# A change to a kernel

A Trainium2 kernel in Tile. Each change is traced through the code before it is run; then its result is given, and at the end why.

## The kernel

This version passes the check below. Parts that the changes do not touch are left out, as marked.

~~~python
from contextlib import ExitStack, nullcontext
import concourse.bass as bass
import concourse.tile as tile
from concourse import mybir
from concourse.bass import IndirectOffsetOnAxis, ds
from concourse.masks import make_identity
from concourse._compat import with_exitstack
F32 = mybir.dt.float32
BF16 = mybir.dt.bfloat16
I32 = mybir.dt.int32
U32 = mybir.dt.uint32
AF = mybir.ActivationFunctionType
OP = mybir.AluOpType
AX = mybir.AxisListType
PSUM = bass.MemoryType.PSUM
DRAM = bass.MemoryType.DRAM
# ... lines 17 to 23 stand in the diff
GS = 4
# ... lines 25 to 31 stand in the diff
def kernel_body(
    ctx: ExitStack,
    tc: tile.TileContext,
    x: bass.AP,
    dst: bass.AP,
    edge: bass.AP,
    u: bass.AP,
# ... lines 39 to 49 left out
):
    nc = tc.nc
    N, D = x.shape
    E, EF = edge.shape
    GF = u.shape[1]
    HID = w1.shape[1]
    NE = gate_w.shape[1]
    NT = N // P
    EJ = E // P
    EP = P * RR
    DC = D // 128
    HC = HID // 128
    FF = 512
    FC = FF // 128
    W2O = DC * FF
    B1O = W2O + FC * D
    WROW = B1O + FC
    NB = (2 * N - NE) // SB + NE
    DR = D + 2
# ... lines 69 to 76 stand in the diff
    x1_d = dram.tile([N, D], F32, name="x1_d")
    xg_d = dram.tile([NE * N, DR], F32, name="xg_d")
    y_d = dram.tile([2 * N, D], F32, name="y_d")
    def halves(o, i):
        return [(o[a:z], i[a:z]) for a, z in ((0, PA), (PA, P))]
    const = ctx.enter_context(tc.tile_pool(name="const", bufs=1))
    row_i = const.tile([128, 128], F32, name="row_i")
    nc.gpsimd.iota(row_i, pattern=[[1, 128]], base=0, channel_multiplier=0,
                   allow_small_or_imprecise_dtypes=True)
    part_i = const.tile([128, 1], F32, name="part_i")
    nc.gpsimd.iota(part_i, pattern=[[0, 1]], base=0, channel_multiplier=1,
                   allow_small_or_imprecise_dtypes=True)
    ident = const.tile([128, 128], F32, name="ident")
    make_identity(nc, ident)
    ones = const.tile([128, 128], F32, name="ones")
# ... lines 92 to 100 left out
    before = const.tile([128, 128], F32, name="before")
    eps_t = const.tile([P, 1], F32, name="eps_t")
    nc.vector.memset(eps_t, EPS)
    meta = ctx.enter_context(tc.tile_pool(name="meta", bufs=1))
# ... lines 105 to 109 left out
    next_i = meta.tile([P, NT], I32, name="next_i")
    cnt_f = meta.tile([P, NT], F32, name="cnt_f")
    stat = meta.tile([P, 2, NT], F32, name="stat")
    gap = meta.tile([1, 1], F32, name="gap")
    M = meta.tile([P, NT + 1, NE], F32, name="M")
    wgt = ctx.enter_context(tc.tile_pool(name="wgt", bufs=1))
    w1x = wgt.tile([128, DC, HID], F32, name="w1x")
    w1a = wgt.tile([EF, 3, HID], F32, name="w1a")
    w2s = wgt.tile([128, HC, D], F32, name="w2s")
    b1c = wgt.tile([128, HC], F32, name="b1c")
    c1 = wgt.tile([128, HC], F32, name="c1")
    u0 = wgt.tile([GF, 1], F32, name="u0")
    gws = wgt.tile([128, DC, NE], F32, name="gws")
    gbs = wgt.tile([P, NE], F32, name="gbs")
    b2b = wgt.tile([P, D], F32, name="b2b")
    fill = wgt.tile([128, DR], F32, name="fill")
    edges = ExitStack()
    di_p = edges.enter_context(tc.tile_pool(name="di_p", bufs=1))
    keep = [di_p.tile([P, RR, j], F32, name="keep%d" % c) for c, j in enumerate(JR)]
    bar = [di_p.tile([P, RR, j], F32, name="bar%d" % c) for c, j in enumerate(JR)]
    kall = di_p.tile([P, len(JR), RR], F32, name="kall")
    rawp = edges.enter_context(tc.tile_pool(name="raw", bufs=2))
    chunks = []
# ... lines 133 to 137 left out
    def load_edges(i):
        c, s, n = chunks[i]
        e0, J = REG[c]
        raw = rawp.tile([P, RR, JS, EF], F32, name="raw")
        src = edge[e0:e0 + EP * J].rearrange("(p r j) f -> p r j f", p=P, j=J)
        for o, i_ in halves(raw[:, :, :n], src[:, :, s:s + n]):
            nc.sync.dma_start(o.rearrange("p r j f -> p r (j f)"), i_.rearrange("p r j f -> p r (j f)"))
        raws[i] = raw
    rwp = edges.enter_context(tc.tile_pool(name="rw", bufs=2))
    ix = edges.enter_context(tc.tile_pool(name="ix", bufs=1))
    chp = edges.enter_context(tc.tile_pool(name="ch", bufs=1))
    eps = edges.enter_context(tc.tile_pool(name="eps", bufs=1, space=PSUM))
    mlp = ExitStack()
    ld = mlp.enter_context(tc.tile_pool(name="ld", bufs=2))
    ga = mlp.enter_context(tc.tile_pool(name="ga", bufs=4))
    wk = mlp.enter_context(tc.tile_pool(name="wk", bufs=2))
    htp = mlp.enter_context(tc.tile_pool(name="ht", bufs=HC + 1))
    gtp = mlp.enter_context(tc.tile_pool(name="gt", bufs=2))
    sm = mlp.enter_context(tc.tile_pool(name="sm", bufs=2))
    xrp = mlp.enter_context(tc.tile_pool(name="xr", bufs=1))
    pTp = mlp.enter_context(tc.tile_pool(name="pT", bufs=2, space=PSUM))
    pHp = mlp.enter_context(tc.tile_pool(name="pH", bufs=2, space=PSUM))
    pOp = mlp.enter_context(tc.tile_pool(name="pO", bufs=2, space=PSUM))
    pGp = mlp.enter_context(tc.tile_pool(name="pG", bufs=1, space=PSUM))
# ... lines 162 to 170 stand in the diff
        src = bass.AP(tensor=dst.tensor, offset=dst.offset + e0, ap=[[L, P], [1, L + 1]])
        if c == 0:
            nc.vector.memset(di[:, L:], N)
            nc.scalar.dma_start(di[0:P - 1], src[0:P - 1])
# ... lines 175 to 181 stand in the diff
        k3, b3 = (t[c].rearrange("p r j -> p (r j)") for t in (keep, bar))
        nc.vector.tensor_tensor(k3, di[:, 0:L], di[:, 1:L + 1], op=OP.is_equal)
# ... lines 184 to 217 stand in the diff
            for j in reversed(range(n)):
                x_j, su, mx = raw[:, :, j, :], rw[:, :, j, 0:EF], rw[:, :, j, EF:]
                if prev is None:
                    nc.scalar.copy(su, x_j)
                    nc.scalar.copy(mx, x_j)
                    prev = x_j, x_j
# ... lines 224 to 309 stand in the diff
        nc.tensor.matmul(ps_b, ones[:100, :P], dsx.rearrange("p q k -> p (q k)"), start=True, stop=True)
        nc.scalar.copy(b1r, ps_b)
    nhalf = ix.tile([P, NT], F32, name="nhalf")
    acc1 = ix.tile([P, NT], F32, name="acc1")
    acc2 = ix.tile([P, NT], F32, name="acc2")
    blk_f = ix.tile([P, NT], F32, name="blk_f")
    blk_i = ix.tile([P, NT], I32, name="blk_i")
    rp = ix.tile([P, NT + 1], F32, name="rp")
    sh = ix.tile([P, P], F32, name="sh")
    wrap = ix.tile([P, P], F32, name="wrap")
    def more_constants():
        nc.vector.tensor_scalar(nhalf, node_i, -0.5, None, op0=OP.add)
        nc.vector.memset(rp[:, NT:], float(E))
        nc.vector.tensor_scalar(sh, row_i[:P, :P], 1.0, part_i[:P], op0=OP.add, op1=OP.is_equal)
        nc.vector.tensor_scalar(wrap, row_i[:P, :P], float(P - 1), None, op0=OP.is_equal)
        nc.vector.tensor_scalar(wrap, wrap, ident[:P, 0:1], None, op0=OP.mult)
        nc.vector.tensor_scalar(before, row_i, part_i, None, op0=OP.is_gt)
# ... lines 327 to 335 stand in the diff
    def take_blocks(a, z):
        cols = slice(a, z)
# ... lines 338 to 345 stand in the diff
    def find_edge(t):
# ... lines 347 to 371 stand in the diff
        nc.vector.memset(J, float(JR[0]))
        nc.vector.memset(q0, 0.0)
        for k in range(1, c + 1):
            nc.vector.tensor_scalar(m, f, float(REG[k - 1][0]), None, op0=OP.is_lt)
            for t, d in ((e0, REG[k][0] - REG[k - 1][0]), (J, JR[k] - JR[k - 1]), (q0, EP)):
                nc.vector.scalar_tensor_tensor(t, m, float(d), t, op0=OP.mult, op1=OP.add)
        q, q_i, rj = tmp("q"), tmp("q_i", I32), tmp("rj")
# ... lines 379 to 383 left out
        nc.vector.tensor_copy(q, q_i)
        nc.vector.tensor_scalar(q, q, 1.0, None, op0=OP.add)
        nc.vector.tensor_mul(m, q, J)
        nc.vector.tensor_add(m, m, e0)
        nc.vector.scalar_tensor_tensor(cross[:, cols], end, nf, m, op0=OP.mult, op1=OP.is_gt)
        nc.vector.tensor_scalar(gate_m[:, cols], cross[:, cols], 2.0, -1.0, op0=OP.mult, op1=OP.add)
        nc.vector.tensor_scalar(gate_m[:, cols], gate_m[:, cols], BIG, None, op0=OP.mult)
# ... lines 391 to 397 stand in the diff
        nc.vector.tensor_sub(m, m, node_i[:, cols])
        nc.vector.scalar_tensor_tensor(first_i[:, cols], m, nf, node_i[:, cols], op0=OP.mult, op1=OP.add)
    def stats(pool, ins, rs, nb, tag):
        n = len(ins)
        mv = pool.tile([P, n, 2], F32, name="mv" + tag)
        for i, a in enumerate(ins):
            bs = pool.tile([P, 6], F32, name="bs" + tag)
# ... lines 405 to 409 left out
    G = [{} for _ in GRP]
    def take_x(g):
        a, z = GRP[g]
        xt = ld.tile([P, GS, D], F32, name="xt", bufs=3)
        nc.sync.dma_start(xt[:, :z - a], x[a * P:z * P].rearrange("(i p) d -> p i d", p=P))
        G[g]["xt"] = xt
    def stats_x(g, half):
        a, z = GRP[g]
        n, xt = z - a, G[g]["xt"]
        if half == 0:
            G[g]["mv"] = sm.tile([P, GS, 2], F32, name="mva")
        for i in range(n)[half * 2:half * 2 + 2]:
# ... lines 422 to 430 stand in the diff
        G[g]["nb"], G[g]["rs1"] = nb, rs1 = sm.tile([P, GS], F32, name="nba"), sm.tile([P, GS], F32, name="rs1")
        nc.vector.reciprocal(rs[:, :n], rs[:, :n])
        nc.vector.scalar_tensor_tensor(nb[:, :n], mv[:, :n, 0], -1.0, rs[:, :n], op0=OP.mult, op1=OP.mult)
        nc.vector.tensor_scalar(rs1[:, :n], rs[:, :n], 1.0, None, op0=OP.add)
    def norm_x(g):
        n = GRP[g][1] - GRP[g][0]
        G[g]["xn"] = xn = wk.tile([P, GS, D], F32, name="xn", bufs=1)
        for i in range(n):
            nc.scalar.activation(xn[:, i, :], G[g]["xt"][:, i, :], AF.Identity, scale=G[g]["rs"][:, i:i + 1],
                                 bias=G[g]["nb"][:, i:i + 1])
    def keep_x(g):
        n = GRP[g][1] - GRP[g][0]
        xt = G[g]["xt"]
        for i in range(n):
            nc.scalar.activation(xt[:, i, :], xt[:, i, :], AF.Identity, scale=G[g]["rs1"][:, i:i + 1],
                                 bias=G[g]["nb"][:, i:i + 1])
        nc.gpsimd.tensor_tensor(xt[:, :n], xt[:, :n], b2b[:, None, :].to_broadcast([P, n, D]), op=OP.add)
    def take_edges(c, g, i):
        t = GRP[g][0] + i
        if i == 0:
            G[g]["at"] = ld.tile([P, GS, 2 * EF], F32, name="at")
            G[g]["a3"] = wk.tile([P, GS, EF], F32, name="a3")
            G[g]["cg"] = []
        G[g]["cg"].append(ga.tile([P, 2 * EF], F32, name="cg"))
# ... lines 455 to 471 left out
            G[g]["inT"] = wk.tile([128, DC + 3, GS * P], F32, name="inT")
        rows_k = 128 if k < DC else EF
        pT = pTp.tile([128, GS * P], F32, name="pT")
# ... lines 475 to 481 left out
    def hidden(g, m):
        n = GRP[g][1] - GRP[g][0]
        inT = G[g]["inT"]
# ... lines 485 to 495 left out
    def output(g, i):
        pO = pOp.tile([P, D], F32, name="pO")
        for m in range(HC):
            nc.tensor.matmul(pO, G[g]["hT"][m][:, i * P:(i + 1) * P], w2s[:, m, :], start=(m == 0), stop=(m == HC - 1))
        G[g].setdefault("pO", []).append(pO)
    def residual(g, i):
        xt = G[g]["xt"]
        nc.vector.tensor_add(xt[:, i, :], G[g]["pO"][i], xt[:, i, :])
        if i == 0:
            G[g]["mvb"] = sm.tile([P, GS, 2], F32, name="mvb")
# ... lines 506 to 516 stand in the diff
        a, z = GRP[g]
        G[g]["xr"] = xr = xrp.tile([P, GS, 2, DR], F32, name="xr")
        for i in range(z - a):
# ... lines 520 to 539 stand in the diff
        G[g]["V8"], G[g]["I8"] = V8, I8 = gtp.tile([P, GS, 8], F32, name="V8"), gtp.tile([P, GS, 8], U32, name="I8")
        nc.vector.tensor_tensor(lg[:, :n], G[g]["pL"][:, :n * NE].rearrange("p (i e) -> p i e", e=NE),
                                gbs[:, None, :].to_broadcast([P, n, NE]), op=OP.add)
        for i in range(n):
            nc.vector.max(V8[:, i, :], lg[:, i, :])
            nc.vector.max_index(I8[:, i, :], V8[:, i, :], lg[:, i, :])
# ... lines 546 to 548 left out
    def rank(g):
        a, z = GRP[g]
        n, m0 = z - a, NT - z
        i2 = gtp.tile([P, GS, 2], F32, name="i2")
        nc.vector.tensor_copy(i2[:, :n], G[g]["I8"][:, :n, 0:2])
        G[g]["mk"] = mk = gtp.tile([P, GS, 2, NE], F32, name="mk")
        nc.vector.tensor_tensor(mk[:, :n], i2[:, :n, :, None].to_broadcast([P, n, 2, NE]),
                                row_i[:P, None, None, 0:NE].to_broadcast([P, n, 2, NE]), op=OP.is_equal)
        mm = gtp.tile([P, GS, NE], F32, name="mm")
# ... lines 558 to 564 stand in the diff
    def place(g):
        a, z = GRP[g]
        n, xr, mk, dv = z - a, G[g]["xr"], G[g]["mk"], G[g]["dv"]
        rk = gtp.tile([P, GS, NE], F32, name="rk")
        nc.vector.tensor_tensor(rk[:, :n], G[g]["pR"][:, :n * NE].rearrange("p (i e) -> p i e", e=NE),
                                erow[:, None, :].to_broadcast([P, n, NE]), op=OP.add)
# ... lines 571 to 581 left out
    def send(g, i):
        for k in range(2):
# ... lines 584 to 587 left out
            tc.add_to_no_dep_group("rows", d.ins)
            nc.gpsimd.memset(gap, 0.0)
    tasks = []
    def at_slot(T, fn, *a, cost=0.0):
        tasks.append((T, len(tasks), fn, a, cost))
    stream = edge_stream()
# ... lines 594 to 599 stand in the diff
        for m in range(HC):
            at_slot(B + m, hidden, g, m)
        for i in range(n):
            at_slot(B + HC + i, output, g, i)
# ... lines 604 to 740 stand in the diff
            nc.gpsimd.dma_start(xg_d.rearrange("(e n) d -> n e d", n=N)[h * 128:(h + 1) * 128],
                                fill[:, None, :].to_broadcast([128, NE, DR]))
        tasks.sort(key=lambda t: t[:2])
        T, credit = 0, SLOT
        for slot, _, fn, args, cost in tasks:
            while slot > T:
# ... lines 747 to 751 left out
                T, credit = T + 1, min(credit, 0.0) + SLOT
# ... lines 753 to 756 left out
        for _ in stream:
# ... lines 758 to 764 left out
    for t, src in ((gmb, gamma), (btb, beta)):
        nc.scalar.dma_start(t, bass.AP(tensor=src.tensor, offset=src.offset, ap=[[0, P], [1, src.shape[0]]]))
# ... lines 767 to 770 left out
    with tc.tile_pool(name="rt", bufs=1) as rt, tc.tile_pool(name="rps", bufs=1, space=PSUM) as rps:
        pc = rps.tile([NB, NE], F32, name="pc")
        nc.tensor.matmul(pc, ones[:P, :NB], M[:, NT, :], start=True, stop=True)
        cnt = rt.tile([NB, NE], F32, name="cnt_e")
# ... lines 775 to 800 left out
        nc.vector.scalar_tensor_tensor(skip, jc, float(SB), skip, op0=OP.mult, op1=OP.add)
        nc.vector.tensor_scalar(jc, jc, float(SB), q, op0=OP.mult, op1=OP.min)
# ... lines 803 to 808 left out
        ps = rps.tile([128, NB], F32, name="ps")
        nc.tensor.matmul(ps, skip.to_broadcast([NB, 128]), ident[:NB, :NB], start=True, stop=True)
        nc.vector.tensor_copy(seen, ps)
    with tc.tile_pool(name="wp", bufs=3) as wpp, tc.tile_pool(name="xg", bufs=4) as xgp, \
            tc.tile_pool(name="bk", bufs=3) as bk, \
            tc.tile_pool(name="pX", bufs=2, space=PSUM) as pXp, tc.tile_pool(name="pB", bufs=4, space=PSUM) as pBp, \
            tc.tile_pool(name="pY", bufs=2, space=PSUM) as pYp:
# ... lines 816 to 828 left out
            far = xgp.tile([128, 2], F32, name="far")
# ... lines 830 to 867 left out
    with tc.tile_pool(name="yl", bufs=3) as yl, tc.tile_pool(name="ft", bufs=2) as ft, \
            tc.tile_pool(name="fm", bufs=FS + 2) as fm:
        for t0 in range(0, NT, FS):
# ... lines 871 to 905 left out
    wpack = _np.concatenate([by_partition(ew1), by_partition(ew2), by_partition(eb1[:, :, None])], axis=2)
    wpack = wpack.reshape(-1, wpack.shape[2])
# ... lines 908 to 923 left out
~~~

## The check

Each version is built for the chip and then run in the instruction-level simulator with its race detector on. The run must end, and the outputs must be finite and agree with the reference within bounds. A version can fail by a data race, a semaphore race, a deadlock, NaN or inf, wrong values, a read of memory that it has not written, or a refusal by the build. The simulator fills memory that was never written with NaN and refuses most reads of bytes that still belong to an earlier tile. Tile gives a tile its slot at its first write; tiles of one tag take their slots in the order in which the code first writes them, while other ready work may be reordered; a deadlock over slots is found when the kernel is built.

## Change 1, to the kernel above

~~~diff
--- before.py
+++ after.py
@@ -17,7 +17,7 @@
 P = 125
 PA = 80
 RR = 8
-JR = (5, 5, 5, 10, 11, 22, 28, 14)
+JR = (7, 3, 5, 10, 11, 22, 28, 14)
 GR = (1, 1, 1, 2, 2, 3, 2, 1)
 JS = 3
 KB = 250
@@ -25,7 +25,8 @@
 FS = 5
 SB = 256
 SLOTS = 12
-SLOT = 4.3
+SLOT = 4.6
+IB = (2, 2, 4, 5)
 BIG = 3.4028234663852886e38
 EPS = 1e-05
 @with_exitstack
@@ -69,8 +70,9 @@
     NG = (NT + GS - 1) // GS
     REG = [(E - EP * sum(JR[:c + 1]), j) for c, j in enumerate(JR)]
     GRP = [(max(0, NT - GS * (g + 1)), NT - GS * g) for g in range(NG)]
-    assert N == NT * P and E == EJ * P and EP * sum(JR) == E and NT % FS == 0 and sum(GR) == NG
-    assert wpack.shape[1] == WROW and D == DC * 128 and GF <= 128 and EF <= 128
+    assert N == NT * P and E == EJ * P and EP * sum(JR) == E and NT % FS == 0 and sum(GR) == NG and sum(IB) == NG
+    assert EP * JR[0] >= N
+    assert NT <= GS * NE and wpack.shape[1] == WROW and D == DC * 128 and GF <= 128 and EF <= 128
     dram = ctx.enter_context(tc.tile_pool(name="dram", bufs=1, space=DRAM))
     rows_d = dram.tile([E, 2 * EF], F32, name="rows_d")
     carry_d = dram.tile([len(JR) * EP, 2 * EF], F32, name="carry_d")
@@ -162,9 +164,16 @@
     nf = ix.tile([P, 1], F32, name="nf")
     misfit = ix.tile([1, 1], I32, name="misfit")
     early = rwp.tile([P, RR, JS, 2 * EF], F32, name="rw").rearrange("p r j f -> p (r j f)")
-    viol = early[:, 0:EJ]
+    ids100 = early[:100, 0:E // 100 + 1].bitcast(I32)
+    viol = early[:100, E // 100 + 1:2 * (E // 100) + 1]
+    limit = ix.tile([100, 1], F32, name="limit")
     dis = [ix.tile([P, RR * J + 1], I32, name="di%d" % c) for c, (e0, J) in enumerate(REG)]
-    edge_ids = ix.tile([1, len(JR) - 1], I32, name="edge_ids")
+    def load_all_ids():
+        L = E // 100
+        nc.vector.memset(ids100[:, L:], N)
+        src = bass.AP(tensor=dst.tensor, offset=dst.offset, ap=[[L, 100], [1, L + 1]])
+        nc.scalar.dma_start(ids100[0:99], src[0:99])
+        nc.scalar.dma_start(ids100[99:100, 0:L], src[99:100, 0:L])
     def load_ids(c):
         e0, J = REG[c]
         L, di = RR * J, dis[c]
@@ -175,7 +184,7 @@
             nc.scalar.dma_start(di[P - 1:P, 0:L], src[P - 1:P, 0:L])
         else:
             for o, i in halves(di, src):
-                nc.scalar.dma_start(o, i)
+                (nc.scalar if c == 1 else nc.sync).dma_start(o, i)
     def mark_runs(c):
         J = JR[c]
         L, di = RR * J, dis[c]
@@ -184,34 +193,34 @@
         nc.vector.tensor_scalar(b3, k3, 2.0, -1.0, op0=OP.mult, op1=OP.add)
         nc.vector.tensor_scalar(b3, b3, BIG, None, op0=OP.mult)
         nc.vector.tensor_reduce(kall[:, c], keep[c], AX.X, OP.min)
+    def limits():
+        nc.vector.memset(limit, 2.0 * N)
+        at_p = ix.tile([100, 1], F32, name="at_p")
+        for c in range(len(JR) - 1):
+            lo, q = P * GRP[sum(GR[:c + 1]) - 1][0], REG[c][0] // (E // 100) - 1
+            assert REG[c][0] % (E // 100) == 0
+            nc.vector.tensor_scalar(at_p, part_i[:100], float(q), float(lo - 2 * N), op0=OP.is_equal, op1=OP.mult)
+            nc.vector.tensor_add(limit, limit, at_p)
     def check_fit():
-        for c, (e0, J) in enumerate(REG):
-            L, di, v0 = RR * J, dis[c], RR * sum(JR[:c])
-            nc.vector.tensor_tensor(viol[:, v0:v0 + L], di[:, 0:L], di[:, 1:L + 1], op=OP.is_gt)
-        red = ix.tile([P, 2], F32, name="red")
-        nc.vector.memset(red, 0.0)
+        L = E // 100
+        red = ix.tile([100, 2], F32, name="red")
+        nc.vector.tensor_tensor(viol, ids100[:, 0:L], ids100[:, 1:L + 1], op=OP.is_gt)
         nc.vector.tensor_reduce(red[:, 0:1], viol, AX.X, OP.max)
-        idf = ix.tile([1, len(JR) - 1], F32, name="idf")
-        nc.vector.tensor_copy(idf, edge_ids)
-        for c in range(len(JR) - 1):
-            lo = P * GRP[sum(GR[:c + 1]) - 1][0]
-            nc.vector.tensor_scalar(idf[:, c:c + 1], idf[:, c:c + 1], float(lo), None, op0=OP.is_ge)
-        nc.vector.tensor_reduce(red[0:1, 1:2], idf, AX.X, OP.max)
+        nc.vector.tensor_tensor(red[:, 1:2], ids100[:, L - 1:L], limit, op=OP.is_ge)
         ps_v = eps.tile([P, 2], F32, name="ps")
-        nc.tensor.matmul(ps_v, ones[:P, :P], red, start=True, stop=True)
+        nc.tensor.matmul(ps_v, ones[:100, :P], red, start=True, stop=True)
         bad = ix.tile([P, 1], F32, name="bad")
         nc.vector.tensor_reduce(bad, ps_v, AX.X, OP.add)
-        nc.vector.tensor_scalar(bad, bad, 1.0, None, op0=OP.min)
-        nc.vector.tensor_scalar(nf, bad, -1.0, 1.0, op0=OP.mult, op1=OP.add)
-        nc.vector.tensor_copy(misfit, bad[0:1, :])
+        nc.vector.tensor_scalar(misfit, bad[0:1, :], 1.0, None, op0=OP.min)
+        nc.vector.tensor_scalar(nf, bad, 0.0, None, op0=OP.is_equal)
     prevs = {}
     stored = [False] * len(JR)
-    def edge_stream():
+    def steps():
         for i, (c, s, n) in enumerate(chunks):
             e0, J = REG[c]
-            if c > 1 and s + n == J:
+            if c and s + n == J:
                 mark_runs(c)
-                yield 1.3
+                yield 1.5, False, None
             raw, prev = raws.pop(i), prevs.pop(c, None)
             rw = rwp.tile([P, RR, JS, 2 * EF], F32, name="rw")
             bcast = [P, RR, EF]
@@ -224,86 +233,108 @@
                 else:
                     nc.vector.tensor_tensor(su, prev[0], keep[c][:, :, s + j, None].to_broadcast(bcast), op=OP.mult)
                     nc.vector.tensor_tensor(mx, prev[1], bar[c][:, :, s + j, None].to_broadcast(bcast), op=OP.min)
-                    yield 1.9
+                    yield 1.9, False, None
                     nc.vector.tensor_tensor(su, su, x_j, op=OP.add)
                     nc.vector.tensor_tensor(mx, mx, x_j, op=OP.max)
                     prev = su, mx
                     if j:
-                        yield 1.9
+                        yield 1.9, True, None
             prevs[c] = prev
             r0 = EP * sum(JR[:c])
             to = rows_d[r0:r0 + EP * J].rearrange("(p r j) f -> p r j f", p=P, j=J)
             for o, i_ in halves(to[:, :, s:s + n], rw[:, :, :n]):
                 nc.sync.dma_start(o.rearrange("p r j f -> p r (j f)"), i_.rearrange("p r j f -> p r (j f)"))
             if i + 2 < len(chunks):
-                load_edges(i + 2)
-            yield 1.9
-            if s == 0:
-                for cost in chain_runs(c):
-                    yield cost
-                stored[c] = True
+                (later.append if c == s == 0 else load_edges)(i + 2)
+                c2, s2, n2 = chunks[i + 2]
+                if c2 > 1 and s2 + n2 == JR[c2]:
+                    load_ids(c2)
+            yield 1.9, True, c if s == 0 else None
+    later = []
+    between = []
+    def edge_stream():
+        parts, of = [], 0
+        def next_part():
+            for cost in parts.pop(0)():
+                yield cost
+            stored[of] = not parts
+        for cost, whole, end in steps():
+            yield cost
+            if whole and parts:
+                yield from next_part()
+            if end is not None:
+                while parts:
+                    yield from next_part()
+                parts, of = chain_runs(end), end
+                yield from next_part()
+                while end == 0 and parts:
+                    between.pop(0)()
+                    yield from next_part()
+        while parts:
+            yield from next_part()
     chain = [None]
     def chain_runs(c):
         prev = prevs.pop(c)
         ct = chp.tile([P, RR, 2 * EF], F32, name="ct")
-        kb = chp.tile([P, RR], F32, name="kbar")
-        nc.vector.tensor_scalar(kb, kall[:, c], 2.0, -1.0, op0=OP.mult, op1=OP.add)
-        nc.vector.tensor_scalar(kb, kb, BIG, None, op0=OP.mult)
-        run = tuple(a[:, RR - 1, :] for a in prev)
-        for h in range(2):
-            nc.scalar.copy(ct[:, RR - 1, h * EF:(h + 1) * EF], run[h])
-        for r in reversed(range(RR - 1)):
-            to = ct[:, r, 0:EF], ct[:, r, EF:]
-            nc.vector.scalar_tensor_tensor(to[0], run[0], kall[:, c, r:r + 1], prev[0][:, r, :], op0=OP.mult, op1=OP.add)
-            nc.vector.scalar_tensor_tensor(to[1], run[1], kb[:, r:r + 1], prev[1][:, r, :], op0=OP.min, op1=OP.max)
-            run = to
-            if r % 3 == 0:
-                yield 2.0
-        kp = chp.tile([P, RR], F32, name="kp")
-        nc.vector.tensor_tensor_scan(kp[:, ::-1], kall[:, c, ::-1], kall[:, c, ::-1], 1.0, op0=OP.mult, op1=OP.min)
-        kb = chp.tile([P, RR], F32, name="kbar2")
-        nc.vector.tensor_scalar(kb, kp, 2.0, -1.0, op0=OP.mult, op1=OP.add)
-        nc.vector.tensor_scalar(kb, kb, BIG, None, op0=OP.mult)
-        pk = eps.tile([EF, 3, P], F32, name="ps")
-        nc.tensor.transpose(pk[:, 0, :], kp[:, 0:1].to_broadcast([P, EF]), ident[:P, :P])
-        for h in range(2):
-            nc.tensor.transpose(pk[:, 1 + h, :], ct[:, 0, h * EF:(h + 1) * EF], ident[:P, :P])
-        st = chp.tile([EF, 2, P + 1], F32, name="st", bufs=2)
-        for h in range(2):
-            if chain[0] is None:
-                nc.vector.memset(st[:, h, P:], 0.0)
-            else:
-                nc.vector.tensor_copy(st[:, h, P:], chain[0][:, h, 0:1])
-        yield 0.7
-        kk = chp.tile([EF, 2, P], F32, name="kk")
-        nc.vector.tensor_copy(kk[:, 0, :], pk[:, 0, :])
-        nc.vector.tensor_scalar(kk[:, 1, :], kk[:, 0, :], 2.0, -1.0, op0=OP.mult, op1=OP.add)
-        nc.vector.tensor_scalar(kk[:, 1, :], kk[:, 1, :], BIG, None, op0=OP.mult)
-        for h in range(2):
-            nc.vector.tensor_tensor_scan(st[:, h, P - 1::-1], kk[:, h, ::-1], pk[:, 1 + h, ::-1], st[:, h, P:],
-                                         op0=(OP.mult, OP.min)[h], op1=(OP.add, OP.max)[h])
-        chain[0] = st
-        pc = eps.tile([P, 2 * EF], F32, name="ps")
-        for h in range(2):
-            nc.tensor.transpose(pc[:, h * EF:(h + 1) * EF], st[:, h, 1:], ident[:EF, :EF])
-        yield 1.6
-        tmp = chp.tile([P, RR, EF], F32, name="tmp")
-        for h, k, o0, o1 in ((0, kp, OP.mult, OP.add), (1, kb, OP.min, OP.max)):
-            cs = ct[:, :, h * EF:(h + 1) * EF]
-            nc.vector.tensor_tensor(tmp, pc[:, None, h * EF:(h + 1) * EF].to_broadcast([P, RR, EF]),
-                                    k[:, :, None].to_broadcast([P, RR, EF]), op=o0)
-            nc.vector.tensor_tensor(cs, cs, tmp, op=o1)
-            if h:
-                nc.sync.dma_start(carry_d[EP * c:EP * (c + 1)].rearrange("(p r) f -> p r f", p=P), ct)
-            yield 1.9
+        kb, kp, kb2 = (chp.tile([P, RR], F32, name=nm) for nm in ("kbar", "kp", "kbar2"))
+        def over_runs():
+            nc.vector.tensor_scalar(kb, kall[:, c], 2.0, -1.0, op0=OP.mult, op1=OP.add)
+            nc.vector.tensor_scalar(kb, kb, BIG, None, op0=OP.mult)
+            nc.vector.tensor_tensor_scan(kp[:, ::-1], kall[:, c, ::-1], kall[:, c, ::-1], 1.0, op0=OP.mult, op1=OP.min)
+            nc.vector.tensor_scalar(kb2, kp, 2.0, -1.0, op0=OP.mult, op1=OP.add)
+            nc.vector.tensor_scalar(kb2, kb2, BIG, None, op0=OP.mult)
+            run = tuple(a[:, RR - 1, :] for a in prev)
+            for h in range(2):
+                nc.scalar.copy(ct[:, RR - 1, h * EF:(h + 1) * EF], run[h])
+            for r in reversed(range(RR - 1)):
+                to = ct[:, r, 0:EF], ct[:, r, EF:]
+                nc.vector.scalar_tensor_tensor(to[0], run[0], kall[:, c, r:r + 1], prev[0][:, r, :], op0=OP.mult, op1=OP.add)
+                nc.vector.scalar_tensor_tensor(to[1], run[1], kb[:, r:r + 1], prev[1][:, r, :], op0=OP.min, op1=OP.max)
+                run = to
+                if r % 3 == 0:
+                    yield 1.8
+            pk = eps.tile([EF, 3, P], F32, name="ps")
+            nc.tensor.transpose(pk[:, 0, :], kp[:, 0:1].to_broadcast([P, EF]), ident[:P, :P])
+            for h in range(2):
+                nc.tensor.transpose(pk[:, 1 + h, :], ct[:, 0, h * EF:(h + 1) * EF], ident[:P, :P])
+            over_runs.pk = pk
+        def over_partitions():
+            pk = over_runs.pk
+            st = chp.tile([EF, 2, P + 1], F32, name="st", bufs=2)
+            for h in range(2):
+                if chain[0] is None:
+                    nc.vector.memset(st[:, h, P:], 0.0)
+                else:
+                    nc.vector.tensor_copy(st[:, h, P:], chain[0][:, h, 0:1])
+            kk = chp.tile([EF, 2, P], F32, name="kk")
+            nc.vector.tensor_copy(kk[:, 0, :], pk[:, 0, :])
+            nc.vector.tensor_scalar(kk[:, 1, :], kk[:, 0, :], 2.0, -1.0, op0=OP.mult, op1=OP.add)
+            nc.vector.tensor_scalar(kk[:, 1, :], kk[:, 1, :], BIG, None, op0=OP.mult)
+            for h in range(2):
+                nc.vector.tensor_tensor_scan(st[:, h, P - 1::-1], kk[:, h, ::-1], pk[:, 1 + h, ::-1], st[:, h, P:],
+                                             op0=(OP.mult, OP.min)[h], op1=(OP.add, OP.max)[h])
+            chain[0] = st
+            over_runs.pc = pc = eps.tile([P, 2 * EF], F32, name="ps")
+            for h in range(2):
+                nc.tensor.transpose(pc[:, h * EF:(h + 1) * EF], st[:, h, 1:], ident[:EF, :EF])
+            yield 2.0
+        def to_runs():
+            tmp = chp.tile([P, RR, EF], F32, name="tmp")
+            for h, k, o0, o1 in ((0, kp, OP.mult, OP.add), (1, kb2, OP.min, OP.max)):
+                cs = ct[:, :, h * EF:(h + 1) * EF]
+                nc.vector.tensor_tensor(tmp, over_runs.pc[:, None, h * EF:(h + 1) * EF].to_broadcast([P, RR, EF]),
+                                        k[:, :, None].to_broadcast([P, RR, EF]), op=o0)
+                nc.vector.tensor_tensor(cs, cs, tmp, op=o1)
+                yield 1.9
+            nc.gpsimd.dma_start(carry_d[EP * c:EP * (c + 1)].rearrange("(p r) f -> p r f", p=P), ct)
+        return [over_runs, over_partitions, to_runs]
     NBK = E // KB
     QB = NBK // 100
-    ids100 = early[:100, EJ:EJ + QB * KB].bitcast(I32)
     dsf = ix.tile([100, QB], F32, name="dsf")
-    dsx = early[:100, EJ + QB * KB:EJ + QB * KB + QB * 100].rearrange("p (q k) -> p q k", k=100)
+    dsx = early[:100, 2 * (E // 100) + 1:2 * (E // 100) + 1 + QB * 100].rearrange("p (q k) -> p q k", k=100)
     b1r = ix.tile([P, NBK], F32, name="b1r")
     def block_starts():
-        nc.vector.tensor_copy(dsf, ids100.rearrange("p (q k) -> p q k", k=KB)[:, :, 0])
+        nc.vector.tensor_copy(dsf, ids100[:, 0:E // 100].rearrange("p (q k) -> p q k", k=KB)[:, :, 0])
         nc.vector.tensor_tensor(dsx, ident[:100, None, :100].to_broadcast([100, QB, 100]),
                                 dsf[:, :, None].to_broadcast([100, QB, 100]), op=OP.mult)
         ps_b = eps.tile([P, NBK], F32, name="ps")
@@ -327,9 +358,9 @@
         nc.vector.memset(cnt_f, 0.0)
         nc.vector.memset(M[:, 0, :], 0.0)
     dst_b = dst.rearrange("(b k) -> b k", k=KB)
-    def node_cols(c):
-        g0 = sum(GR[:c])
-        return GRP[g0 + GR[c] - 1][0], GRP[g0][1]
+    def node_cols(b):
+        g0 = sum(IB[:b])
+        return GRP[g0 + IB[b] - 1][0], GRP[g0][1]
     def find_block(t):
         junk = ix.tile([P, NBK], BF16, name="junk")
         nc.scalar.activation(junk, b1r, AF.Sign, scale=-1.0, bias=nhalf[:, t:t + 1], accum_out=acc1[:, t:t + 1])
@@ -338,8 +369,8 @@
         nc.vector.tensor_scalar(blk_f[:, cols], acc1[:, cols], float(NBK), 0.5, op0=OP.add, op1=OP.mult)
         nc.vector.tensor_scalar(blk_f[:, cols], blk_f[:, cols], -1.0, 0.0, op0=OP.add, op1=OP.max)
         nc.vector.tensor_copy(blk_i[:, cols], blk_f[:, cols])
-        for t in range(a, z):
-            gbs_[t] = ix.tile([P, KB], I32, name="gb", bufs=3)
+        for t in reversed(range(a, z)):
+            gbs_[t] = ix.tile([P, KB], I32, name="gb", bufs=4)
             nc.gpsimd.indirect_dma_start(out=gbs_[t], out_offset=None, in_=dst_b,
                                          in_offset=IndirectOffsetOnAxis(ap=blk_i[:, t:t + 1], axis=0))
     gbs_ = {}
@@ -347,25 +378,35 @@
         junk = ix.tile([P, NBK], BF16, name="junk")
         nc.scalar.activation(junk[:, :KB], gbs_.pop(t), AF.Sign, scale=-1.0, bias=nhalf[:, t:t + 1],
                              accum_out=acc2[:, t:t + 1])
-    def index_nodes(c):
-        a, z = node_cols(c)
+    ends = {}
+    def bounds(b):
+        a, z = node_cols(b)
         n = z - a
         cols = slice(a, z)
-        def tmp(name, dt=F32):
-            return ix.tile([P, NT], dt, name=name)[:, 0:n]
         nc.vector.tensor_scalar(rp[:, cols], acc2[:, cols], float(KB), 0.5, op0=OP.add, op1=OP.mult)
         nc.vector.scalar_tensor_tensor(rp[:, cols], blk_f[:, cols], float(KB), rp[:, cols], op0=OP.mult, op1=OP.add)
-        ps_e = eps.tile([P, NT], F32, name="ps")
+        ends[b] = ps_e = pGp.tile([P, GS * NE], F32, name="pg")
         nc.tensor.matmul(ps_e[:, :n], sh, rp[:, cols], start=True, stop=False)
         nc.tensor.matmul(ps_e[:, :n], wrap, rp[:, a + 1:z + 1], start=False, stop=True)
-        end = tmp("end")
-        nc.vector.tensor_copy(end, ps_e[:, :n])
-        cnt = tmp("cnt")
-        nc.vector.tensor_sub(cnt, end, rp[:, cols])
+    def counts(b):
+        a, z = node_cols(b)
+        cols = slice(a, z)
+        cnt = ix.tile([P, NT], F32, name="cnt")[:, 0:z - a]
+        nc.vector.tensor_sub(cnt, ends[b], rp[:, cols])
         nc.vector.scalar_tensor_tensor(cnt, cnt, nf, cnt_f[:, cols], op0=OP.mult, op1=OP.add)
         nc.vector.tensor_scalar(ne_n[:, cols], cnt, 1.0, None, op0=OP.min)
         nc.vector.tensor_scalar(rc_n[:, cols], cnt, 1.0, None, op0=OP.max)
         nc.vector.reciprocal(rc_n[:, cols], rc_n[:, cols])
+    def index_nodes(b):
+        a, z = node_cols(b)
+        n = z - a
+        cols = slice(a, z)
+        c = region[sum(IB[:b + 1]) - 1]
+        def tmp(name, dt=F32):
+            return ix.tile([P, NT], dt, name=name)[:, 0:n]
+        end = tmp("end")
+        nc.vector.tensor_copy(end, ends[b][:, :n])
+        ends[b] = end
         f, e0, J, q0, m = tmp("f"), tmp("e0"), tmp("J"), tmp("q0"), tmp("m")
         nc.vector.tensor_scalar(f, rp[:, cols], float(E - 1), None, op0=OP.min)
         nc.vector.memset(e0, float(REG[0][0]))
@@ -391,7 +432,7 @@
         nc.vector.tensor_scalar(m, q, float(EP), -2.0 * EP, op0=OP.is_equal, op1=OP.mult)
         nc.vector.tensor_add(q, q, m)
         nc.vector.tensor_add(q, q, q0)
-        nc.vector.tensor_scalar(next_i[:, cols], q, 0.0, float(EP * (c + 1) - 1), op0=OP.max, op1=OP.min)
+        nc.vector.tensor_scalar(next_i[:, cols], q, nf, 0.0, op0=OP.mult, op1=OP.max)
         nc.vector.scalar_tensor_tensor(m, e0, -2.0, f, op0=OP.mult, op1=OP.add)
         nc.vector.scalar_tensor_tensor(m, J, float(-EP), m, op0=OP.mult, op1=OP.add)
         nc.vector.tensor_scalar(m, m, float(E), None, op0=OP.add)
@@ -422,9 +463,10 @@
             bs = sm.tile([P, 6], F32, name="bsa")
             nc.vector.bn_stats(bs, xt[:, i, :])
             nc.vector.bn_aggr(G[g]["mv"][:, i, :], bs)
-        if half:
-            G[g]["rs"] = rs = sm.tile([P, GS], F32, name="rsa")
-            nc.scalar.activation(rs[:, :n], G[g]["mv"][:, :n, 1], AF.Sqrt, bias=eps_t)
+    def root_x(g):
+        n = GRP[g][1] - GRP[g][0]
+        G[g]["rs"] = rs = sm.tile([P, GS], F32, name="rsa")
+        nc.scalar.activation(rs[:, :n], G[g]["mv"][:, :n, 1], AF.Sqrt, bias=eps_t)
     def scale_x(g):
         n = GRP[g][1] - GRP[g][0]
         rs, mv = G[g]["rs"], G[g]["mv"]
@@ -506,11 +548,13 @@
         bs = sm.tile([P, 6], F32, name="bsb")
         nc.vector.bn_stats(bs, xt[:, i, :])
         nc.vector.bn_aggr(G[g]["mvb"][:, i, :], bs)
+    def root_b(g):
+        a, z = GRP[g]
+        nc.sync.dma_start(x1_d[a * P:z * P].rearrange("(i p) d -> p i d", p=P), G[g]["xt"][:, :z - a])
+        nc.scalar.activation(stat[:, 0, a:z], G[g]["mvb"][:, :z - a, 1], AF.Sqrt, bias=eps_t)
     def scale_b(g):
         a, z = GRP[g]
         n, rs, nb, mv = z - a, stat[:, 0, a:z], stat[:, 1, a:z], G[g]["mvb"]
-        nc.sync.dma_start(x1_d[a * P:z * P].rearrange("(i p) d -> p i d", p=P), G[g]["xt"][:, :n])
-        nc.scalar.activation(rs, mv[:, :n, 1], AF.Sqrt, bias=eps_t)
         nc.vector.reciprocal(rs, rs)
         nc.vector.scalar_tensor_tensor(nb, mv[:, :n, 0], -1.0, rs, op0=OP.mult, op1=OP.mult)
     def norm_b(g):
@@ -520,20 +564,21 @@
             t = a + i
             nc.scalar.activation(xr[:, i, :, 0:D], G[g]["xt"][:, i, None, :].to_broadcast([P, 2, D]), AF.Identity,
                                  scale=stat[:, 0, t:t + 1], bias=stat[:, 1, t:t + 1])
-    def turn_b(g, i):
-        pG = pGp.tile([128, DC, P], F32, name="pg")
-        for k in range(DC):
-            nc.tensor.transpose(pG[:, k, :], G[g]["xr"][:, i, 0, k * 128:(k + 1) * 128], ident[:P, :P])
-        gT = gtp.tile([128, DC, P], F32, name="gT", bufs=4)
-        nc.scalar.copy(gT, pG)
-        G[g].setdefault("gT", []).append(gT)
+    def turn_b(g, k):
+        n = GRP[g][1] - GRP[g][0]
+        if k == 0:
+            G[g]["gT"] = gtp.tile([128, DC, GS * P], F32, name="gT", bufs=1)
+        pT = pTp.tile([128, GS * P], F32, name="pT")
+        for i in range(n):
+            nc.tensor.transpose(pT[:, i * P:(i + 1) * P], G[g]["xr"][:, i, 0, k * 128:(k + 1) * 128], ident[:P, :P])
+        nc.scalar.copy(G[g]["gT"][:, k, :n * P], pT[:, :n * P])
     def logits(g):
         n = GRP[g][1] - GRP[g][0]
-        G[g]["pL"] = pL = pOp.tile([P, D], F32, name="pO")
+        G[g]["pL"] = pL = pGp.tile([P, GS * NE], F32, name="pg")
         for i in range(n):
             for k in range(DC):
-                nc.tensor.matmul(pL[:, i * NE:(i + 1) * NE], G[g]["gT"][i][:, k, :], gws[:, k, :], start=(k == 0),
-                                 stop=(k == DC - 1))
+                nc.tensor.matmul(pL[:, i * NE:(i + 1) * NE], G[g]["gT"][:, k, i * P:(i + 1) * P], gws[:, k, :],
+                                 start=(k == 0), stop=(k == DC - 1))
     def choose(g):
         n = GRP[g][1] - GRP[g][0]
         lg = gtp.tile([P, GS, NE], F32, name="lg")
@@ -558,7 +603,11 @@
         nc.vector.tensor_add(mm[:, :n], mk[:, :n, 0], mk[:, :n, 1])
         for i in range(n):
             nc.vector.tensor_add(M[:, m0 + i + 1, :], M[:, m0 + i, :], mm[:, i, :])
-        G[g]["pR"] = pR = pOp.tile([P, D], F32, name="pO")
+        G[g]["mm"] = mm
+    def rank_2(g):
+        a, z = GRP[g]
+        n, m0, mm = z - a, NT - z, G[g]["mm"]
+        G[g]["pR"] = pR = pGp.tile([P, GS * NE], F32, name="pg")
         nc.tensor.matmul(pR[:, :n * NE], before[:P, :P], mm[:, :n].rearrange("p i e -> p (i e)"), start=True, stop=False)
         nc.tensor.matmul(pR[:, :n * NE], ones[:P, :P], M[:, m0:m0 + n].rearrange("p i e -> p (i e)"),
                          start=False, stop=True)
@@ -594,6 +643,9 @@
     def edges_until(c):
         while not stored[c]:
             next(stream)
+    def run_edges(us):
+        while us > 0:
+            us -= next(stream)
     region = [c for c, k in enumerate(GR) for _ in range(k)]
     for g, (a, z) in enumerate(GRP):
         B, n = SLOTS * g, z - a
@@ -604,137 +656,157 @@
     for g, (a, z) in enumerate(GRP):
         B, n = SLOTS * g, z - a
         if g:
-            at_slot(B - 13, take_x, g)
-            at_slot(B - 11, stats_x, g, 0, cost=1.2)
-            at_slot(B - 10, stats_x, g, 1, cost=1.2)
-            at_slot(B - 9, scale_x, g, cost=0.5)
+            if g > 1:
+                at_slot(B - 17, take_x, g)
+                at_slot(B - 14, stats_x, g, 0, cost=1.2)
+                at_slot(B - 13, stats_x, g, 1, cost=1.2)
+            at_slot(B - 11, root_x, g)
+            at_slot(B - 10, scale_x, g, cost=0.5)
             at_slot(B - 9, norm_x, g)
             for i in range(n):
-                at_slot(B - 8 + i // 2, take_edges, region[g], g, i)
+                at_slot(B - 9 + i // 2, take_edges, region[g], g, i)
+            at_slot(B - 7, keep_x, g)
             for k in range(DC):
-                at_slot(B - 7 + k, turn, g, k)
-            at_slot(B - 6, keep_x, g)
+                at_slot(B - 6 + k, turn, g, k)
             for i in range(n):
-                at_slot(B - 5 + i // 2, join_edges, g, i, cost=0.6)
-                at_slot(B - 4 + i // 2, mask_edges, g, i)
+                at_slot(B - 6 + i // 2, join_edges, g, i, cost=0.6)
+                at_slot(B - 5 + i // 2, mask_edges, g, i)
             for k in range(DC, DC + 3):
                 at_slot(B - 3 + k - DC, turn, g, k)
         for i in range(n):
             at_slot(B + HC + 1 + i, residual, g, i, cost=1.1)
-        at_slot(B + SLOTS + 1, scale_b, g, cost=0.4)
-        at_slot(B + SLOTS + 2, norm_b, g)
+        at_slot(B + SLOTS + 1, root_b, g)
+        at_slot(B + SLOTS + 2, scale_b, g, cost=0.3)
+        at_slot(B + SLOTS + 3, norm_b, g)
+        for k in range(DC):
+            at_slot(B + SLOTS + 4 + k, turn_b, g, k)
+        at_slot(B + SLOTS + 6, logits, g)
+        at_slot(B + SLOTS + 7, choose, g, cost=2.2)
+        at_slot(B + SLOTS + 8, rank, g, cost=1.3)
+        at_slot(B + SLOTS + 9, rank_2, g)
+        at_slot(B + SLOTS + 10, place, g, cost=1.5)
         for i in range(n):
-            at_slot(B + SLOTS + 3, turn_b, g, i)
-        at_slot(B + SLOTS + 4, logits, g)
-        at_slot(B + SLOTS + 5, choose, g, cost=2.2)
-        at_slot(B + SLOTS + 6, rank, g, cost=1.3)
-        at_slot(B + SLOTS + 7, place, g, cost=1.5)
-        for i in range(n):
-            at_slot(B + SLOTS + 8 + i // 2, send, g, i)
-    for c in range(1, len(JR)):
-        a, z = node_cols(c)
-        T = SLOTS * sum(GR[:c]) - 10
-        for t0 in range(a, z, GS):
-            t1 = min(z, t0 + GS)
-            U = T - 5 * ((z - t0 + GS - 1) // GS)
-            for t in range(t0, t1):
-                at_slot(U, find_block, t)
-                at_slot(U + 3, find_edge, t)
-            at_slot(U + 1, take_blocks, t0, t1, cost=0.3)
-        at_slot(T, index_nodes, c, cost=3.5)
-    with tc.manual_schedule():
-        load_ids(0)
-        load_edges(0)
-        load_edges(1)
-        nc.scalar.dma_start(ids100, dst.rearrange("(p k) -> p k", p=100))
-        for c in range(1, len(JR)):
-            load_ids(c)
-        for c in range(len(JR) - 1):
-            nc.scalar.dma_start(edge_ids[:, c:c + 1], dst[REG[c][0] - 1:REG[c][0]].rearrange("(a b) -> a b", a=1))
-        take_x(0)
+            at_slot(B + SLOTS + 10 + i // 2, send, g, i)
+    for b in range(1, len(IB)):
+        a, z = node_cols(b)
+        per = 2 if b == 1 else 1
+        U = max(0, SLOTS * (sum(IB[:b]) - 1) - 10 - (z - a) // per)
+        for i, t in enumerate(reversed(range(a, z))):
+            at_slot(U + i // per, find_block, t)
+            at_slot(U + i // per + 1 + GS // per + GS // per // 2, find_edge, t)
+        for t0 in range(z - GS, a - GS, -GS):
+            t1 = t0 + GS
+            at_slot(U + (z - t1) // per + GS // per, take_blocks, max(t0, a), t1, cost=0.5)
+        T = SLOTS * sum(IB[:b]) - 12
+        at_slot(T, bounds, b, cost=0.4)
+        at_slot(T + 1, index_nodes, b, cost=4.0)
+        at_slot(T + 1, counts, b, cost=1.0)
+    def bulk_1():
         nc.gpsimd.dma_start(w1x, w1[0:D].rearrange("(k p) h -> p k h", p=128))
         nc.gpsimd.dma_start(w1a, w1[D:D + 3 * EF].rearrange("(k p) h -> p k h", p=EF))
-        w1u = xrp.tile([P, GS, 2, DR], F32, name="xr").rearrange("p i k d -> p (i k d)")[:GF, 0:HID]
+        G[0]["w1u"] = w1u = xrp.tile([P, GS, 2, DR], F32, name="xr").rearrange("p i k d -> p (i k d)")[:GF, 0:HID]
         nc.gpsimd.dma_start(w1u, w1[D + 3 * EF:D + 3 * EF + GF])
         nc.gpsimd.dma_start(u0, u[0:1].rearrange("a g -> g a"))
         nc.gpsimd.dma_start(b1c, b1.rearrange("(k p) -> p k", p=128))
+        nc.gpsimd.dma_start(b2b, bass.AP(tensor=b2.tensor, offset=b2.offset, ap=[[0, P], [1, D]]))
+    def bulk_2():
+        nc.gpsimd.dma_start(w2s, w2.rearrange("(k p) d -> p k d", p=128))
+        nc.gpsimd.dma_start(gws, gate_w.rearrange("(k p) e -> p k e", p=128))
+        nc.gpsimd.dma_start(gbs, bass.AP(tensor=gate_b.tensor, offset=gate_b.offset, ap=[[0, P], [1, NE]]))
+    def between_1():
+        index_nodes(0)
+        scale_x(0)
+        norm_x(0)
+    def between_2():
+        stats_x(1, 0)
+        stats_x(1, 1)
+    between += [between_1, between_2]
+    a, z = node_cols(0)
+    with tc.manual_schedule():
+        load_edges(0)
+        load_ids(0)
+        load_all_ids()
+        load_edges(1)
+        take_x(0)
+        load_ids(1)
+        take_x(1)
         more_constants()
+        limits()
+        nc.scalar.copy(gap, eps_t[0:1])
         mark_runs(0)
+        run_edges(6.0)
         block_starts()
-        a, z = node_cols(0)
-        for t in range(a, z):
+        for t in reversed(range(a, z)):
             find_block(t)
-        for _ in range(3):
-            next(stream)
-        take_blocks(a, z)
+        run_edges(3.0)
         check_fit()
-        for t in range(a, z):
+        for t0 in (z - GS, a):
+            take_blocks(t0, t0 + GS)
+        bulk_1()
+        for t in reversed(range(a, z)):
             find_edge(t)
-        mark_runs(1)
         stats_x(0, 0)
         stats_x(0, 1)
+        root_x(0)
+        run_edges(6.0)
+        bounds(0)
         edges_until(0)
     with tc.If(nc.values_load(misfit[0:1, 0:1]) != 0):
         NC = (DC + 3) * GS * P - 1
-        with tc.tile_pool(name="ub", bufs=1) as ub:
-            dst_v = dst.rearrange("(a b) -> a b", b=P)
-            for lo in range(0, N, NC):
-                acc = [wk.tile([128, DC + 3, GS * P], F32, name="inT").rearrange("p k n -> p (k n)")[:EF + 1] for _ in range(2)]
-                nc.vector.memset(acc[0], 0.0)
-                nc.vector.memset(acc[1], -BIG)
-                with tc.For_i(0, EJ, 1) as i:
-                    et = ub.tile([P, EF + 1], F32, name="et")
-                    dt_ = ub.tile([1, P], I32, name="dt_")
-                    df = ub.tile([1, P], F32, name="df")
-                    far = ub.tile([P, 2, EF + 1], F32, name="ob").rearrange("p h f -> p (h f)")[0:1, 0:P]
-                    nc.vector.memset(et[:, EF:], 1.0)
-                    nc.sync.dma_start(et[:, 0:EF], edge[ds(i * P, P), :])
-                    nc.sync.dma_start(dt_, dst_v[ds(i, 1), :])
-                    pt = pTp.tile([128, GS * P], F32, name="pT")[:EF + 1, :P]
-                    nc.tensor.transpose(pt, et, ident[:P, :P])
-                    nc.vector.tensor_scalar(df, dt_, float(-lo), None, op0=OP.add)
-                    nc.vector.tensor_scalar(far, df, 0.0, float(2 * N), op0=OP.is_lt, op1=OP.mult)
-                    nc.vector.tensor_add(df, df, far)
-                    nc.vector.tensor_scalar(dt_, df, float(NC), None, op0=OP.min)
-                    for j in range(P):
-                        v = nc.vector.value_load(dt_[0:1, j:j + 1], min_val=0, max_val=NC)
-                        for h, op in ((0, OP.add), (1, OP.max)):
-                            nc.vector.tensor_tensor(acc[h][:, ds(v, 1)], acc[h][:, ds(v, 1)], pt[:, j:j + 1], op=op)
-                for n0 in range(0, min(NC, N - lo), P):
-                    n = min(P, NC - n0, N - lo - n0)
-                    po = pOp.tile([P, D], F32, name="pO")
-                    ob = ub.tile([P, 2, EF + 1], F32, name="ob")
-                    for h in range(2):
-                        nc.tensor.transpose(po[:n, h * (EF + 1):(h + 1) * (EF + 1)], acc[h][:, n0:n0 + n],
-                                            ident[:EF + 1, :EF + 1])
-                    nc.scalar.copy(ob[:n].rearrange("p h f -> p (h f)"), po[:n, 0:2 * (EF + 1)])
-                    nc.sync.dma_start(rows_d[lo + n0:lo + n0 + n, :].rearrange("p (h f) -> p h f", h=2), ob[:n, :, 0:EF])
-                    for t in range((lo + n0) // P, (lo + n0 + n - 1) // P + 1):
-                        q0, q1 = max(lo + n0, t * P), min(lo + n0 + n, (t + 1) * P)
-                        nc.sync.dma_start(cnt_f[q0 - t * P:q1 - t * P, t:t + 1], ob[q0 - lo - n0:q1 - lo - n0, 0, EF:])
+        space = ld.tile([P, GS, 2 * EF], F32, name="at").rearrange("p i f -> p (i f)")
+        et, ob = space[:, 0:EF + 1], space[:, P:P + 2 * (EF + 1)].rearrange("p (h f) -> p h f", h=2)
+        far, df = space[0:1, P:2 * P], space[0:1, 3 * P:4 * P]
+        dt_ = space[0:1, 4 * P:5 * P].bitcast(I32)
+        dst_v = dst.rearrange("(a b) -> a b", b=P)
+        for lo in range(0, N, NC):
+            acc = [wk.tile([128, DC + 3, GS * P], F32, name="inT").rearrange("p k n -> p (k n)")[:EF + 1] for _ in range(2)]
+            nc.vector.memset(acc[0], 0.0)
+            nc.vector.memset(acc[1], -BIG)
+            with tc.For_i(0, EJ, 1) as i:
+                nc.vector.memset(et[:, EF:], 1.0)
+                nc.sync.dma_start(et[:, 0:EF], edge[ds(i * P, P), :])
+                nc.sync.dma_start(dt_, dst_v[ds(i, 1), :])
+                pt = pTp.tile([128, GS * P], F32, name="pT")[:EF + 1, :P]
+                nc.tensor.transpose(pt, et, ident[:P, :P])
+                nc.vector.tensor_scalar(df, dt_, float(-lo), None, op0=OP.add)
+                nc.vector.tensor_scalar(far, df, 0.0, float(2 * N), op0=OP.is_lt, op1=OP.mult)
+                nc.vector.tensor_add(df, df, far)
+                nc.vector.tensor_scalar(dt_, df, float(NC), None, op0=OP.min)
+                for j in range(P):
+                    v = nc.vector.value_load(dt_[0:1, j:j + 1], min_val=0, max_val=NC)
+                    for h, op in ((0, OP.add), (1, OP.max)):
+                        nc.vector.tensor_tensor(acc[h][:, ds(v, 1)], acc[h][:, ds(v, 1)], pt[:, j:j + 1], op=op)
+            for n0 in range(0, min(NC, N - lo), P):
+                n = min(P, NC - n0, N - lo - n0)
+                po = pOp.tile([P, D], F32, name="pO")
+                for h in range(2):
+                    nc.tensor.transpose(po[:n, h * (EF + 1):(h + 1) * (EF + 1)], acc[h][:, n0:n0 + n],
+                                        ident[:EF + 1, :EF + 1])
+                nc.scalar.copy(ob[:n].rearrange("p h f -> p (h f)"), po[:n, 0:2 * (EF + 1)])
+                nc.sync.dma_start(rows_d[lo + n0:lo + n0 + n, :].rearrange("p (h f) -> p h f", h=2), ob[:n, :, 0:EF])
+                for t in range((lo + n0) // P, (lo + n0 + n - 1) // P + 1):
+                    q0, q1 = max(lo + n0, t * P), min(lo + n0 + n, (t + 1) * P)
+                    nc.sync.dma_start(cnt_f[q0 - t * P:q1 - t * P, t:t + 1], ob[q0 - lo - n0:q1 - lo - n0, 0, EF:])
     with tc.manual_schedule():
-        index_nodes(0)
-        scale_x(0)
-        norm_x(0)
-        a, z = GRP[0]
-        for i in range(z - a):
+        counts(0)
+        for i in range(GS):
             take_edges(0, 0, i)
-        for t, src in ((b2b, b2), (gbs, gate_b)):
-            nc.gpsimd.dma_start(t, bass.AP(tensor=src.tensor, offset=src.offset, ap=[[0, P], [1, src.shape[0]]]))
-        nc.gpsimd.dma_start(w2s, w2.rearrange("(k p) d -> p k d", p=128))
-        nc.gpsimd.dma_start(gws, gate_w.rearrange("(k p) e -> p k e", p=128))
+        load_edges(later.pop())
+        bulk_2()
         ps_u = eps.tile([128, HC], F32, name="ps")
         for m in range(HC):
-            nc.tensor.matmul(ps_u[:, m:m + 1], w1u[:, m * 128:(m + 1) * 128], u0, start=True, stop=True)
+            nc.tensor.matmul(ps_u[:, m:m + 1], G[0]["w1u"][:, m * 128:(m + 1) * 128], u0, start=True, stop=True)
         nc.vector.tensor_add(c1, ps_u, b1c)
         for k in range(DC):
             turn(0, k)
-        for i in range(z - a):
+        keep_x(0)
+        run_edges(3.0)
+        for i in range(GS):
+            run_edges(1.5)
             join_edges(0, i)
             mask_edges(0, i)
         for k in range(DC, DC + 3):
             turn(0, k)
-        keep_x(0)
         nc.vector.memset(fill, 0.0)
         nc.vector.memset(fill[:, D + 1:], float(2 * N))
         for h in range(SB // 128):
~~~

### Trace

1. Hunks in order.
 - Constants: `JR` becomes (7, 3, 5, ...), `SLOT` 4.6, new `IB = (2, 2, 4, 5)`; new asserts.
 - `early` (pool `rwp`, tag "rw") is recut into `ids100`, `viol` and later `dsx`; `limit` and `load_all_ids` are new, `edge_ids` goes.
 - `load_ids` uses two queues; `limits` is new; `check_fit` is rewritten on 100 partitions.
 - `edge_stream` is split into `steps`, chain parts, `later` and `between`; the carry DMA moves to gpsimd.
 - Node indexing is by `IB` blocks; "gb" bufs 3 to 4; `bounds`, `counts` and `index_nodes` are separate, with PSUM tag "pg".
 - `next_i` loses its upper clamp; `root_x`, `root_b` and `rank_2` are split off; `turn_b` uses "pT"; logits and ranks use "pg".
 - The slot table moves; `run_edges` is new; the prologue is reordered; the If body uses an "at" tile.

2. Constants. EP = 125·8 = 1000 and sum(JR) = 7+3+5+10+11+22+28+14 = 100, so E = 100000. NG = sum(GR) = 13, and NT % 5 == 0 with groups of 4 gives NT = 50, N = 6250. sum(IB) = 13 and 7000 ≥ 6250 hold. `NT <= GS * NE` needs NE ≥ 13; NE is not printed, so this is left open.

3. `early` layout. `ids100` takes columns 0..1000, `viol` 1001..2000, and `dsx` 2001..2400 (NBK = 400, QB = 4). The tile has 8·3·2·EF = 48·EF columns, so EF ≥ 51 suffices. The If's `space` needs 5P = 625 ≤ 8·EF, so EF ≥ 79, and `[:EF + 1]` needs EF ≤ 127. EF is not printed; the stated cost of 1.9 for two operations over RR·EF elements suggests about 96, where 768 columns hold 625. No finding. The last column of `ids100` is filled by `memset(ids100[:, L:], N)`, which also covers partition 99.

4. `check_fit` values. `limit` is 2N except at partition q = REG[c][0]/1000 − 1, where it becomes lo. `ids100[q, 999]` is dst[REG[c][0] − 1], the same id as before. For c = 0, q = 92. Both columns of `red` are written. Values close.

5. Chain parts. `over_runs` leaves `pk` in "ps" (bufs 1), and `over_partitions` reads it before `pc` is first written. `between_1` uses no "ps": `index_nodes(0)` takes `ends[0]` from "pg". `pc` is read by `to_runs`, after which `stored[of] = not parts` is set. Region 0's deferred load is made by `load_edges(later.pop())` after the If, and `edges_until(0)` stops at region 1's `mark_runs` yield, before its rows are processed. Closed.

6. "gb". Block 0 issues 8 gathers into 4 slots, then `find_edge` frees them. Does that lock? The fifth gather waits on gpsimd for the first `find_edge`, on scalar, whose own gather is already done. Both loops run `reversed`, so the order matches. No cycle, since only gpsimd stalls.

7. "pg", bufs 1, slots modulo 12: `bounds` at 0, `index_nodes` at 1 (copying out to `end`), `logits` 6, `choose` 7, `rank_2` 9, `place` 10. No lifetimes cross. For b = 1, U = max(0, 12 − 10 − 4) = 0: `find_block` at 0..3, `take_blocks` at 2 and 4, `find_edge` at 4..7, `bounds` at 12. Closed. `xt` (bufs 3): taken at 12g − 17, last read at 12g + 15; xt(g+3) is taken at 12g + 19. Closed.

8. `next_i` without the clamp. If the fit holds, edges of groups up to c lie in regions up to c, so the carry row lies there too; in a misfit `q * nf` is 0. Misfit rows stop below 6250, and later regions start at row 7000. Closed.

9. The "rw" tag in the prologue: `rwp` has `bufs=2`. `load_all_ids()` writes `early` first, so it holds slot A. `run_edges(6.0)` then starts chunk 0, whose rw takes slot B. The chunk builder is left out, but a chunk holds at most JS = 3 columns, the `raw` tile's width. The yields with n = 3:
 - j = 2 only copies on scalar.
 - j = 1 yields 1.9, then 1.9.
 - j = 0 yields 1.9 and is followed by the store and the last 1.9.
 That is four yields. `run_edges(6.0)` counts 6.0 → 4.1 → 2.2 → 0.3 → −1.6: four `next` calls, stopping exactly at the end of chunk 0.

10. `block_starts()` and the `find_block`s follow, then `run_edges(3.0)`, two more `next` calls. The first enters chunk 1: `rw = rwp.tile(...)`, and since `prevs` holds region 0's state, `nc.vector.tensor_tensor(su, prev[0], ...)` is its first write. Which slot can it take? Slot B holds chunk 0's rw, and `prev[0]` is read from it by this same instruction, so B is not free. Slot A is `early`.

11. Is `early` finished by then? The next call is `check_fit()`, whose `nc.vector.tensor_tensor(viol, ids100[:, 0:L], ids100[:, 1:L + 1], op=OP.is_gt)` writes and reads `early`, and `tensor_reduce(red[:, 0:1], viol, ...)` reads it again. Both are on vector, after the chunk 1 write in code order. The write waits for `early`'s release; the release needs the two vector instructions behind it. That is a cycle on one in-order queue.

12. Could the order be changed so that `check_fit` goes first? The section is under `tc.manual_schedule()`, whose name says the written order stands; if ready work were moved ahead here, `check_fit` could run and free slot A. Against the old prologue: three `next` calls came before `check_fit`, staying inside a three-column chunk 0 (yields 1 to 3 of 4), so `early` and one rw sufficed. The new six calls cross the boundary. A smaller chunk 0 crosses it sooner, within `run_edges(6.0)`, so the unseen builder does not rescue it.

13. Remaining places. The gpsimd carry store reads `ct` after both `to_runs` passes. `load_ids(c2)` is issued two chunks before `mark_runs(c2)`. `gT` (bufs 1) is written from B + 16 and read at B + 18, then rewritten at B + 28. None adds an earlier fault.

14. Weighing. The slot cycle of steps 9 to 11 follows from printed counts and holds wherever written order is kept on vector; it would be met when slots are assigned, before any value exists. The unprinted NE and EF leave small room for a refusal. The forecast is a deadlock over the two "rw" slots, found by the build; the one escape is a scheduler that moves `check_fit` ahead.

Verdict before the run: it deadlocks (chance of passing: 24 in 100).

### Result

The version deadlocked.

~~~text
DeadlockException: Deadlock detected!
Tile rw_287 (needed by I-288, InstTensorTensor from kernel.py::234) is waiting for a slot of tag 'rw' (without tag= or offset=, a tile's tag is its name) of pool 'rw' (bufs=2); all of that tag's slots are held by rw_181, rw_250.
If the tiles on a line above must be live at the same time, raise bufs= for their tag or give some of them another tag.
  line 992, in kernel: with _tile.TileContext(nc) as tc:
~~~

## Trying a fix

Steps 9 to 11 found it: `rw_287`, needed by I-288 at line 234, is chunk 1's first write; `rw_181` is `early` and `rw_250` chunk 0's tile, in `bufs=2`. The repair here puts `check_fit()`, the last user of `early`, before `run_edges(3.0)`; no third slot is needed.

~~~diff
--- before.py
+++ after.py
@@ -739,6 +739,6 @@
         for t in reversed(range(a, z)):
             find_block(t)
+        check_fit()
         run_edges(3.0)
-        check_fit()
         for t0 in (z - GS, a):
             take_blocks(t0, t0 + GS)
~~~

After the swap every access to `early` precedes chunk 1's first write on the vector queue, so `rw_181` releases its slot; `check_fit` needs only the ids, `limit` and the "ps" tile that `block_starts` has finished with. No space is added. What remains is a fault hidden behind this one: four "gb" slots for eight gathers, `space` first written inside the loop, or the unprinted NE and EF. Chance of passing: 77 in 100.

The patched version passed the check.

The run confirms that the patched version builds and passes; it was not run on a chip. The patch cures the fault and keeps the change, giving up only the two edge steps written between the block search and `check_fit()`. `bufs=3` on `rwp` is untested and dearer in space. "needs only the ids, `limit` and the "ps" tile" is false: the matmul also reads `ones`.

## Why change 1 failed

Tile frees a slot only after its tile's last use, and in this `tc.manual_schedule()` section the written order held on the vector queue. The first rule is Tile's slot rule; the second shows in the build's refusal. Before the change, three `next` calls came ahead of `check_fit()` and stayed inside a three-column chunk 0, so no third tile of the tag was written while `early` was in use.

On a chip. The build stops while the instructions are being ordered, so no program exists and nothing reaches a chip.

The trace in hindsight. Steps 9 to 11 decided it. One count in step 11 is short: a third vector instruction of `check_fit()` reads `early`, `nc.vector.tensor_tensor(red[:, 1:2], ids100[:, L - 1:L], limit, op=OP.is_ge)`, so the release needs three instructions behind the blocked write, not two. The cycle is the same.

Step 9 rested on the left-out chunk builder and took chunk 0 to have three columns. The patched version's pass supports this: a narrower chunk 0 would reach chunk 1 inside `run_edges(6.0)`, still before the moved `check_fit()`. The account of the old prologue in step 12 rests on the same left-out lines; the first kernel's pass supports it, since its third `next` call would have entered chunk 1 if chunk 0 had fewer columns. Step 12 read `tc.manual_schedule()` from its name; the deadlock settles that `check_fit` was not moved ahead. The doubts over NE and EF in steps 2 and 3 are settled for this check, since the patched version passes with those lines unchanged. The "gb" and "pg" findings of steps 6 and 7 are consistent with that pass.

To carry over. When a scratch view borrows a slot of a rotating tag and the advance of a generator that takes tiles of that tag is changed, count the yields up to the next tile of the tag. Where the borrowed tile's last use and the first write that needs its slot stand on one in-order queue, check that the last use comes first.
